# A change to a kernel

A Trainium2 kernel in raw Bass. Each change is traced through the code before it is run; then its result is given, and at the end why.

## The inputs

From the reference program:

~~~python
kernel_name = 'mk_perceiver_d1_seqx_r2_171e0f'
~~~

The reference program's inputs, by name, type and shape:

~~~text
x: float32 [16, 64, 512]
ctx_1024: float32 [16, 1601, 512]
L0_xattn_Wq: float32 [512, 512]
L0_xattn_Wk: float32 [512, 512]
L0_xattn_Wv: float32 [512, 512]
L0_xattn_Wp: float32 [512, 512]
L0_xattn_bp: float32 [512]
L0_attn_Wq: float32 [512, 512]
L0_attn_bq: float32 [512]
L0_attn_Wk: float32 [512, 512]
L0_attn_bk: float32 [512]
L0_attn_Wv: float32 [512, 512]
L0_attn_bv: float32 [512]
L0_attn_Wo: float32 [512, 512]
L0_attn_bo: float32 [512]
L0_ffn_W_fc: float32 [2048, 512]
L0_ffn_W_proj: float32 [512, 2048]
~~~

## The kernel

This version passes the check below. Parts that the changes do not touch are left out, as marked.

~~~python
import numpy as np
import concourse.bass as bass
from concourse import mybir
from contextlib import ExitStack
F32 = mybir.dt.float32
F32R = mybir.dt.float32r
ALU = mybir.AluOpType
ACT = mybir.ActivationFunctionType
AX = mybir.AxisListType
B, N, M, D = 16, 64, 1601, 512
H, DH = 16, 32
FF = 2048
P = 128
DC = D // P
MP = M + M % 2
TOK = B * N
TT = TOK // P
JT = -(-M // P)
JL = M - (JT - 1) * P
KW = 402
KC = -(-MP // KW)
KWL = MP - (KC - 1) * KW
NBLK = H * DH // P
PAIRS = H // 2
TG = -(-JT // 2)
RING = 3
PT_RING = 4
# ... lines 28 to 57 stand in the diff
assert NU % RING == 0
PV_CREDIT, EXP_CREDIT, O_CREDIT, S_CREDIT, ST_CREDIT = 8, 2, 1, 1, 16
PV_N = NBLK * TG
def kchunk(c):
    return c * KW, KW if c < KC - 1 else KWL
def jtile(t):
    return P if t < JT - 1 else JL
def prologue(nc, x, wq, wk, wv, q_dram, wk_s, wv_s, ident):
    ctx = ExitStack()
    with ctx:
        sb = lambda n, s, d=F32: ctx.enter_context(nc.sbuf_tensor(n, s, d))
        sem = lambda n: ctx.enter_context(nc.semaphore(n))
        xs = sb("p_x", [P, TT, D])
        xn = sb("p_xn", [P, TT, D])
        xnT = sb("p_xnT", [P, DC, TOK])
        wq_sb = sb("p_wq", [P, DC, D])
        wraw = sb("p_wraw", [P, 2, DC, D])
        qs = sb("p_q", [P, NBLK, 2, TOK], F32R)
        stats = sb("p_stats", [P, TT, 6])
        mv = sb("p_mv", [P, TT, 2])
        ve = sb("p_ve", [P, 5, TT])
        ps = [ctx.enter_context(nc.psum_tensor(f"p_ps{i}", [P, 512], F32)) for i in range(4)]
        x_in, wq_in, w_in = sem("p_x_in"), sem("p_wq_in"), sem("p_w_in")
        ident_ok, ln_step, root_ok, xn_ok = sem("p_ident"), sem("p_ln_step"), sem("p_root"), sem("p_xn")
        xt_ps, xt_ok, q_ps, q_hi, q_lo, q_out = (sem("p_xt_ps"), sem("p_xt_ok"), sem("p_q_ps"),
                                                 sem("p_q_hi"), sem("p_q_lo"), sem("p_q_out"))
        w_hi, w_lo = sem("p_w_hi"), sem("p_w_lo")
        block = ctx.enter_context(nc.Block())
        @block.sync
        def _(sp):
            sp.dma_start(xs[:], x.rearrange("(t p) d -> p t d", p=P)).then_inc(x_in, 16)
            sp.dma_start(wq_sb[:], wq.rearrange("(c p) e -> p c e", p=P)).then_inc(wq_in, 16)
            sp.dma_start(wraw[:, 0], wk.rearrange("(c p) e -> p c e", p=P)).then_inc(w_in, 16)
            sp.dma_start(wraw[:, 1], wv.rearrange("(c p) e -> p c e", p=P)).then_inc(w_in, 16)
            sp.wait_ge(q_lo, NBLK * 2)
# ... lines 93 to 95 left out
        def _(pool):
            pool.memset(ident[:], 0.0).then_inc(ident_ok, 1)
            pool.wait_ge(ident_ok, 1)
            pool.affine_select(out=ident[:], in_=ident[:], compare_op=ALU.not_equal, fill=1.0, base=0,
                               pattern=[[-1, P]], channel_multiplier=1).then_inc(ident_ok, 1)
        @block.vector
        def _(dve):
# ... lines 103 to 113 left out
            dve.reciprocal(ve[:, 2, :], ve[:, 1, :]).then_inc(ln_step, 1)
            dve.wait_ge(ln_step, step + 2)
            dve.tensor_tensor(ve[:, 3, :], ve[:, 2, :], ve[:, 2, :], ALU.mult).then_inc(ln_step, 1)
            dve.wait_ge(ln_step, step + 3)
            dve.tensor_tensor(ve[:, 4, :], ve[:, 3, :], ve[:, 0, :], ALU.mult).then_inc(ln_step, 1)
            dve.wait_ge(ln_step, step + 4)
            dve.tensor_scalar(ve[:, 3, :], ve[:, 4, :], -0.5, 1.5, ALU.mult, ALU.add).then_inc(ln_step, 1)
            dve.wait_ge(ln_step, step + 5)
            dve.tensor_tensor(ve[:, 4, :], ve[:, 2, :], ve[:, 3, :], ALU.mult).then_inc(ln_step, 1)
            dve.wait_ge(ln_step, step + 6)
            for t in range(TT):
                dve.tensor_scalar(xn[:, t, :], xs[:, t, :], mv[:, t, 0:1], ve[:, 4, t:t + 1],
                                  ALU.subtract, ALU.mult).then_inc(xn_ok, 1)
            for w, dst in enumerate((wk_s, wv_s)):
                dve.wait_ge(w_hi, w + 1)
                dve.tensor_tensor(dst[:, 1], wraw[:, w], dst[:, 0].bitcast(F32), ALU.subtract).then_inc(w_lo, 1)
            for n in range(NBLK * 2):
# ... lines 131 to 136 left out
        def _(act):
            act.wait_ge(ln_step, 2 * TT + 1)
            act.activation(ve[:, 1, :], ve[:, 0, :], ACT.Sqrt).then_inc(root_ok, 1)
            for w, dst in enumerate((wk_s, wv_s)):
                act.wait_ge(w_in, 32)
                act.activation(dst[:, 0], wraw[:, w], ACT.Copy).then_inc(w_hi, 1)
            for t in range(TT):
                act.wait_ge(xt_ps, t + 1)
                act.activation(xnT[:, :, t * P:(t + 1) * P],
                               ps[t % 4][:].rearrange("p (c q) -> p c q", c=DC), ACT.Copy).then_inc(xt_ok, 1)
            for n in range(NBLK * 2):
                i, half = n // 2, n % 2
                act.wait_ge(q_ps, n + 1)
                act.activation(qs[:, i, 0, half * 512:half * 512 + 512], ps[n % 4][:], ACT.Copy).then_inc(q_hi, 1)
        @block.tensor
        def _(pe):
            pe.wait_ge(ident_ok, 2)
            for t in range(TT):
# ... lines 155 to 157 left out
                for c in range(DC):
                    mm = pe.transpose(ps[t % 4][:, c * P:(c + 1) * P], xn[:, t, c * P:(c + 1) * P], ident[:])
                mm.then_inc(xt_ps, 1)
            pe.wait_ge(wq_in, 16)
            pe.wait_ge(xt_ok, TT)
            for n in range(NBLK * 2):
                i, half = n // 2, n % 2
                if n >= 4:
                    pe.wait_ge(q_lo, n - 3)
                for c in range(DC):
                    mm = pe.matmul(ps[n % 4][:], wq_sb[:, c, i * P:(i + 1) * P],
                                   xnT[:, c, half * 512:half * 512 + 512], start=(c == 0), stop=(c == DC - 1))
                mm.then_inc(q_ps, 1)
def cross_attention(nc, yT, q_dram, o_dram, wk_s, wv_s, ident):
    ctx = ExitStack()
    with ctx:
        sb = lambda n, s, d=F32: ctx.enter_context(nc.sbuf_tensor(n, s, d))
        sem = lambda n: ctx.enter_context(nc.semaphore(n))
        y_raw = sb("y_raw", [P, 2, MP])
        y_hi = sb("y_hi", [P, DC, MP], F32R)
        y_lo = sb("y_lo", [P, DC, MP], F32R)
        k_s = sb("k_s", [P, 2, 2, MP], F32R)
        v_sb = sb("v_sb", [P, JT, D])
        q_s = sb("q_s", [P, 2, NBLK * 2, P], F32R)
        prob = sb("prob", [P, P_RING, MP])
        pT = sb("pT", [P, PT_RING, 512])
        o_sb = sb("o_sb", [P, NBLK, N])
        peak = sb("peak", [P, 2, 4])
        total = sb("total", [P, 2, 4])
        s_ps = ctx.enter_context(nc.psum_tensor("s_ps", [P, KC * 512], F32))
        ring = [ctx.enter_context(nc.psum_tensor(f"ring{i}", [P, 512], F32)) for i in range(RING)]
        o_ps = ctx.enter_context(nc.psum_tensor("o_ps", [P, N], F32))
# ... lines 190 to 195 stand in the diff
        peak_step = sem("peak_step")
        bias_ok, exp_ok, norm_ok = sem("bias_ok"), sem("exp_ok"), sem("norm_ok")
# ... lines 198 to 211 stand in the diff
        def bank(u):
            return ring[(FIRST + u) % RING]
        @block.sync
        def _(sp):
            sp.sem_inc(o_stored, ST_CREDIT)
            def load(batch, c):
                sp.dma_start(y_raw[:, c % 2, :],
                             yT[bass.ds(batch, 1), c].rearrange("a p m -> (a p) m")).then_inc(y_in[c % 2], 16)
            def load_q(batch):
                for k in range(4):
                    for second in range(2):
                        g = 2 * second + k % 2
                        sp.dma_start(
                            q_s[k * DH:(k + 1) * DH, second, :, (k % 2) * N:(k % 2 + 1) * N].bitcast(F32),
                            q_dram[g * DH:(g + 1) * DH, :, bass.ds(batch * N, N)]).then_inc(q_in, 16)
            for c in range(DC):
                if c >= 2:
                    sp.wait_ge(y_lo_ok, c - 1)
                load(0, c)
            sp.wait_ge(q_zero, 1)
            load_q(0)
            def store(batch):
                sp.wait_ge(o_out, O_CREDIT + NBLK * (batch + 1))
                sp.dma_start(o_dram[:, :, bass.ds(batch * N, N)], o_sb[:]).then_inc(o_stored, 16)
            with sp.Fori(0, B - 1) as b:
                for c in range(DC):
                    sp.wait_ge(y_lo_ok, DC * (b + 1) + c - 1)
                    load(b + 1, c)
                sp.wait_ge(s_full, S_CREDIT + 2 * PAIRS * (b + 1))
                load_q(b + 1)
                store(b)
            store(B - 1)
# ... lines 244 to 272 stand in the diff
                                m = jtile(t)
# ... lines 274 to 288 stand in the diff
                        act.wait_ge(bias_ok, pair + 1)
                        dst = prob[:, p % P_RING, :]
                        act.activation(dst[:, 0:3 * KW].rearrange("p (c k) -> p c k", c=3),
                                       s_v[:, 0:3, 0:KW], ACT.Exp, bias=peak[:, p % 2, 2:3], scale=SCALE,
                                       accum_out=total[:, p % 2, 0:1]).then_inc(exp_ok, 1)
# ... lines 294 to 323 stand in the diff
        @block.vector
        def _(dve):
            def split(batch, c):
                dve.wait_ge(y_hi_ok, DC * batch + c + 1)
                dve.tensor_tensor(y_lo[:, c, :], y_raw[:, c % 2, :], y_hi[:, c, :].bitcast(F32),
                                  ALU.subtract).then_inc(y_lo_ok, 1)
            def empty_k(src, act_count, i, c):
                at, w = kchunk(c)
                dve.wait_ge(act_out, act_count)
                k0, k1 = k_s[:, i % 2, 0, at:at + w], k_s[:, i % 2, 1, at:at + w]
                dve.tensor_tensor(k0[64:P], src[0:64, 0:w], k0[0:64].bitcast(F32), ALU.subtract)
                dve.tensor_tensor(k1[0:64], src[64:P, 0:w], k1[64:P].bitcast(F32),
                                  ALU.subtract).then_inc(dve_out, 1)
            def run(batch, order, units):
                u = 0
# ... lines 339 to 345 stand in the diff
                                m = jtile(t)
# ... lines 347 to 360 stand in the diff
                        dve.tensor_reduce(peak[:, p % 2, 1:2], s_v[:, 3, 0:M - 3 * KW], AX.X,
                                          ALU.max).then_inc(peak_step, 1)
                        dve.wait_ge(peak_step, small + 2)
                        dve.tensor_scalar(peak[:, p % 2, 2:3], peak[:, p % 2, 0:1], peak[:, p % 2, 1:2],
# ... lines 365 to 385 stand in the diff
                                dve.tensor_copy(pT[0:m, (TG * i + g) % PT_RING, 0:w],
                                                bank(u)[0:m, 0:w]).then_inc(dve_out, 1)
                            u += 1
            for c in range(DC):
                split(0, c)
            for c in range(KC):
                empty_k(ring[c % RING], c + 1, 0, c)
            with dve.Fori(0, B - 1) as b:
                run(b, STEADY, UNITS)
            run(B - 1, LAST, LAST_UNITS)
        @block.tensor
        def _(pe):
            def three(out, left, right, rows, cols):
                for c in range(DC):
                    for n, (a, b) in enumerate(((0, 0), (1, 0), (0, 1))):
                        mm = pe.matmul(out, left(a, c), right(b, c),
                                       start=(c == 0 and n == 0), stop=(c == DC - 1 and n == 2))
                return mm
            y_part = (y_hi, y_lo)
            def project_k(out, i, c):
                at, w = kchunk(c)
                return three(out[:, 0:w], lambda a, d: wk_s[:, a, d, i * P:(i + 1) * P],
                             lambda a, d: y_part[a][:, d, at:at + w], P, w)
            def project_v(out, t):
                m = jtile(t)
                return three(out[0:m, :], lambda a, d: y_part[a][:, d, t * P:t * P + m],
                             lambda a, d: wv_s[:, a, d, :], m, D)
            def scores(batch, p):
                pair = PAIRS * batch + p
                for c in range(KC):
                    at, w = kchunk(c)
                    if c == 0:
                        pe.wait_ge(exp_ok, EXP_CREDIT + 2 * pair - 1)
                    if c == KC - 1:
                        pe.wait_ge(exp_ok, EXP_CREDIT + 2 * pair)
                    for part in range(2):
                        mm = pe.matmul(s_v[:, c, 0:w], q_s[:, p % 2, p // 2 * 2 + part, :],
                                       k_s[:, (p // 2) % 2, p % 2, at:at + w], start=(part == 0), stop=(part == 1))
                    if c >= KC - 2:
                        mm.then_inc(s_full, 1)
            def run(batch, order, units):
                u = 0
                number = {(x[0], x[1]): n for n, x in enumerate(units)}
                for step in order:
                    if step[0] == "V":
                        pe.wait_ge(y_lo_ok, DC * (batch + 1))
                        for t in range(JT):
                            emptied(pe, batch, units, u - RING)
# ... lines 434 to 487 stand in the diff
            for c in range(KC):
                if c >= RING:
                    pe.wait_ge(dve_out, c - RING + 1)
                project_k(ring[c % RING], 0, c).then_inc(full, 1)
            pe.wait_ge(dve_out, KC)
            with pe.Fori(0, B - 1) as b:
                run(b, STEADY, UNITS)
            run(B - 1, LAST, LAST_UNITS)
def three_passes(pe, out, left, right):
    for c in range(DC):
        for n, (a, b) in enumerate(((0, 0), (1, 0), (0, 1))):
            mm = pe.matmul(out, left(a, c), right(b, c),
                           start=(c == 0 and n == 0), stop=(c == DC - 1 and n == 2))
    return mm
def project_and_norm(nc, tag, left, w, x, xnT, rows, ident, load=None, split_hi=None, split_lo=None,
                     ready=None, bias=None):
    ctx = ExitStack()
    with ctx:
        sb = lambda n, s, d=F32: ctx.enter_context(nc.sbuf_tensor(f"{tag}_{n}", s, d))
        sem = lambda n: ctx.enter_context(nc.semaphore(f"{tag}_{n}"))
        stats, mv = sb("stats", [P, TT, 6]), sb("mv", [P, TT, 2])
        ve = sb("ve", [P, 5, TT])
        bank = [ctx.enter_context(nc.psum_tensor(f"{tag}_ps{i}", [P, 512], F32)) for i in range(8)]
        biased, added, step, var_ok, root_ok = sem("biased"), sem("added"), sem("step"), sem("var"), sem("root")
        xn_ok, full, turned, hi_ok, lo_ok = sem("xn_ok"), sem("full"), sem("turned"), sem("hi_ok"), sem("lo_ok")
        block = ctx.enter_context(nc.Block())
        xn = rows.rearrange("p (t d) -> p t d", t=TT)
        HALF = TT // 2
        @block.sync
        def _(sp):
# ... lines 518 to 520 left out
        def _(pool):
            bias(pool, biased)
        @block.vector
        def _(dve):
# ... lines 525 to 527 left out
            for half in range(2):
                tiles = range(half * HALF, (half + 1) * HALF)
                for t in tiles:
                    dve.wait_ge(biased, t + 1)
                    dve.wait_ge(full, t + 1)
                    dve.tensor_tensor(x[:, t, :], bank[t % 4][:], x[:, t, :], ALU.add).then_inc(added, 1)
# ... lines 534 to 537 left out
                first = n - HALF
                for k, t in enumerate(tiles):
                    dve.wait_ge(step, first + k + 1)
                    dve.bn_aggr(mv[:, t, :], stats[:, t, :]).then_inc(step, 1)
                    n += 1
                at = slice(half * HALF, (half + 1) * HALF)
                dve.wait_ge(step, n)
                dve.tensor_scalar_add(ve[:, 0, at], mv[:, at, 1], EPS).then_inc(var_ok, 1)
                dve.wait_ge(root_ok, half + 1)
                dve.reciprocal(ve[:, 2, at], ve[:, 1, at]).then_inc(step, 1)
                n += 1
                for out, a, b in ((3, 2, 2), (4, 3, 0)):
                    dve.wait_ge(step, n)
                    dve.tensor_tensor(ve[:, out, at], ve[:, a, at], ve[:, b, at], ALU.mult).then_inc(step, 1)
                    n += 1
                dve.wait_ge(step, n)
                dve.tensor_scalar(ve[:, 3, at], ve[:, 4, at], -0.5, 1.5, ALU.mult, ALU.add).then_inc(step, 1)
                n += 1
                dve.wait_ge(step, n)
                dve.tensor_tensor(ve[:, 4, at], ve[:, 2, at], ve[:, 3, at], ALU.mult).then_inc(step, 1)
                n += 1
                dve.wait_ge(step, n)
                for t in tiles:
                    dve.tensor_scalar(xn[:, t, :], x[:, t, :], mv[:, t, 0:1], ve[:, 4, t:t + 1],
                                      ALU.subtract, ALU.mult).then_inc(xn_ok, 1)
            for t in range(TT):
                dve.wait_ge(hi_ok, t + 1)
                dve.tensor_tensor(xnT[:, 1, :, t * P:(t + 1) * P],
                                  bank[4 + t % 4][:].rearrange("p (c q) -> p c q", c=DC),
                                  xnT[:, 0, :, t * P:(t + 1) * P].bitcast(F32), ALU.subtract).then_inc(lo_ok, 1)
        @block.scalar
        def _(act):
            if split_hi:
                split_hi(act)
            for half in range(2):
                at = slice(half * HALF, (half + 1) * HALF)
                act.wait_ge(var_ok, half + 1)
                act.activation(ve[:, 1, at], ve[:, 0, at], ACT.Sqrt).then_inc(root_ok, 1)
            for t in range(TT):
                act.wait_ge(turned, t + 1)
                act.activation(xnT[:, 0, :, t * P:(t + 1) * P],
                               bank[4 + t % 4][:].rearrange("p (c q) -> p c q", c=DC),
                               ACT.Copy).then_inc(hi_ok, 1)
        @block.tensor
        def _(pe):
            if ready:
                ready(pe)
            for t in range(TT):
                if t >= 4:
                    pe.wait_ge(added, t - 3)
                three_passes(pe, bank[t % 4][:], lambda a, c: left[:, a, c, t * P:(t + 1) * P],
                             lambda a, c: w[:, a, c, :]).then_inc(full, 1)
            for t in range(TT):
# ... lines 591 to 593 left out
                for c in range(DC):
                    mm = pe.transpose(bank[4 + t % 4][:, c * P:(c + 1) * P], xn[:, t, c * P:(c + 1) * P], ident[:])
                mm.then_inc(turned, 1)
def cross_output(nc, x, o_dram, wp, bp, att, x_sb, xnT, w_raw, w_in, attn_w, ident):
    ctx = ExitStack()
    with ctx:
        rows = ctx.enter_context(nc.sbuf_tensor("co_rows", [P, TT * D], F32))
# ... lines 601 to 603 left out
        sem = lambda n: ctx.enter_context(nc.semaphore(n))
        wp_in, o_in, x_in, bp_in = sem("wp_in"), sem("o_in"), sem("x_in"), sem("bp_in")
        split_up, split_low = sem("co_split_hi"), sem("co_split_lo")
        o_raw = rows[:].rearrange("p (c t) -> p c t", c=DC)
        def load(sp):
# ... lines 609 to 612 left out
            for n, w in enumerate(attn_w):
                sp.dma_start(w_raw[:, n], w.rearrange("(c p) e -> p c e", p=P)).then_inc(w_in[n], 16)
        def split_hi(act):
            act.wait_ge(wp_in, 16)
            act.activation(wp_s[:, 0], wp_raw[:], ACT.Copy).then_inc(split_up, 1)
            act.wait_ge(o_in, 16)
            for c in range(DC):
                act.activation(att[:, 0, c, :], o_raw[:, c, :], ACT.Copy).then_inc(split_up, 1)
# ... lines 621 to 634 left out
        project_and_norm(nc, "co", att, wp_s, x_sb, xnT, rows[:], ident, load, split_hi, split_lo, ready, bias)
def qkv(nc, xnT, w_raw, w_in, bq, bk, bv, qT, kT, v_sb):
    ctx = ExitStack()
    with ctx:
        sb = lambda n, s, d=F32: ctx.enter_context(nc.sbuf_tensor(n, s, d))
        sem = lambda n: ctx.enter_context(nc.semaphore(n))
        w_s = sb("aw_s", [P, 3, 2, DC, D], F32R)
        b_col = sb("b_col", [P, 2, NBLK])
        bv_sb = sb("bv_sb", [P, D])
        bank = [ctx.enter_context(nc.psum_tensor(f"qkv_ps{i}", [P, 512], F32)) for i in range(8)]
        b_in, bv_in, hi_ok, lo_ok = sem("b_in"), sem("bv_in"), sem("aw_hi"), sem("aw_lo")
        full, qk_out, v_out = sem("qkv_full"), sem("qk_out"), sem("v_out")
        block = ctx.enter_context(nc.Block())
        QK = 2 * NBLK * 2
        @block.sync
        def _(sp):
            for n, b in enumerate((bq, bk)):
# ... lines 652 to 654 left out
        def _(act):
            for n in range(3):
                act.wait_ge(w_in[n], 16)
                act.activation(w_s[:, n, 0], w_raw[:, n], ACT.Copy).then_inc(hi_ok, 1)
            act.wait_ge(b_in, 32)
            for u in range(QK):
                n, i, half = u // 8, u // 2 % NBLK, u % 2
                act.wait_ge(full, u + 1)
                act.activation((qT, kT)[n][:, i, half * 512:(half + 1) * 512], bank[u % 8][:], ACT.Identity,
                               bias=b_col[:, n, i:i + 1]).then_inc(qk_out, 1)
        @block.vector
        def _(dve):
# ... lines 667 to 671 left out
            for t in range(TT):
                dve.wait_ge(full, QK + t + 1)
                dve.tensor_tensor(v_sb[:, t, :], bank[(QK + t) % 8][:], bv_sb[:], ALU.add).then_inc(v_out, 1)
        @block.tensor
        def _(pe):
            for u in range(QK):
                n, i, half = u // 8, u // 2 % NBLK, u % 2
# ... lines 679 to 681 left out
                three_passes(pe, bank[u % 8][:], lambda a, c: w_s[:, n, a, c, i * P:(i + 1) * P],
                             lambda a, c: xnT[:, a, c, half * 512:(half + 1) * 512]).then_inc(full, 1)
            pe.wait_ge(lo_ok, 3)
            for t in range(TT):
                pe.wait_ge(qk_out, QK - 7 + t)
                three_passes(pe, bank[(QK + t) % 8][:], lambda a, c: xnT[:, a, c, t * P:(t + 1) * P],
                             lambda a, c: w_s[:, 2, a, c, :]).then_inc(full, 1)
def self_attention(nc, qT, kT, v_sb, alibi, wo, att, wo_s, ident):
    ctx = ExitStack()
    with ctx:
        sb = lambda n, s, d=F32: ctx.enter_context(nc.sbuf_tensor(n, s, d))
        sem = lambda n: ctx.enter_context(nc.semaphore(n))
        wo_raw = sb("wo_raw", [P, DC, D])
        al_sb = sb("al_sb", [P, 4, 4 * N])
        sc = sb("sc", [P, 2, H, N])
        ex = sb("ex", [P, 2, H, N])
        pr = sb("pr", [P, 2, H * N])
        pT = sb("sa_pT", [P, 2, H, N])
        small = sb("sa_small", [P, 2, 3, H])
        s_ps = ctx.enter_context(nc.psum_tensor("sa_s", [P, 4, 512], F32))
        t_ps = [ctx.enter_context(nc.psum_tensor(f"sa_t{i}", [P, 4, 2, N], F32)) for i in range(2)]
        o_ps = ctx.enter_context(nc.psum_tensor("sa_o", [P, 2, 512], F32))
        al_in, wo_in, wo_hi, wo_lo = sem("al_in"), sem("wo_in"), sem("wo_hi"), sem("wo_lo")
        s_full, s_out, max_ok, sub_ok, exp_ok = sem("sa_s_full"), sem("sa_s_out"), sem("sa_max"), sem("sa_sub"), sem("sa_exp")
        sum_ok, rec_ok, pr_ok = sem("sa_sum"), sem("sa_rec"), sem("sa_pr")
        turned, pT_act, pT_dve, pv_ok, o_hi, o_lo = (sem("sa_turned"), sem("sa_pT_act"), sem("sa_pT_dve"),
                                                     sem("sa_pv"), sem("sa_o_hi"), sem("sa_o_lo"))
        block = ctx.enter_context(nc.Block())
        @block.sync
        def _(sp):
            sp.dma_start(al_sb[:].rearrange("p g k -> p (g k)"), alibi.broadcast_to((P, H * N))).then_inc(al_in, 16)
            sp.dma_start(wo_raw[:], wo.rearrange("(c p) e -> p c e", p=P)).then_inc(wo_in, 16)
        @block.gpsimd
        def _(pool):
            for t in range(TT + 1):
                if t < TT:
# ... lines 718 to 721 left out
                    pool.tensor_tensor(ex[:, k], sc[:, k], small[:, k, 0, :].unsqueeze(2).broadcast_to((P, H, N)),
                                       ALU.subtract).then_inc(sub_ok, 1)
                if t >= 1:
# ... lines 725 to 728 left out
                    pool.tensor_tensor(pr[:, k].rearrange("p (h n) -> p h n", h=H), ex[:, k],
                                       small[:, k, 2, :].unsqueeze(2).broadcast_to((P, H, N)),
                                       ALU.mult).then_inc(pr_ok, 1)
        def turned_blocks(t, n):
            for a in range(2):
                for b in range(2):
                    yield (pT[b * N:(b + 1) * N, t % 2, 8 * n + a:8 * n + 8:2, :],
                           t_ps[n][a * N:(a + 1) * N, :, b, :])
        @block.vector
        def _(dve):
            dve.wait_ge(al_in, 16)
            def soft(t):
                k = t % 2
                dve.wait_ge(s_full, t + 1)
                if t >= 2:
                    dve.wait_ge(sub_ok, t - 1)
                dve.scalar_tensor_tensor(sc[:, k].rearrange("p (g i) n -> p g (i n)", g=4), s_ps[:, :, 0:4 * N],
                                         SCALE, al_sb[:], ALU.mult, ALU.add).then_inc(s_out, 1)
                dve.wait_ge(s_out, t + 1)
                dve.tensor_reduce(small[:, k, 0, :], sc[:, k], AX.X, ALU.max).then_inc(max_ok, 1)
            def normal(t):
# ... lines 750 to 753 left out
                dve.tensor_reduce(small[:, k, 1, :], ex[:, k], AX.X, ALU.add).then_inc(sum_ok, 1)
                dve.wait_ge(sum_ok, t + 1)
                dve.reciprocal(small[:, k, 2, :], small[:, k, 1, :]).then_inc(rec_ok, 1)
            def turn(t):
                for n in range(2):
                    dve.wait_ge(turned, 2 * t + n + 1)
                    dve.wait_ge(pT_act, 2 * t + n + 1)
                    if t >= 2:
                        dve.wait_ge(pv_ok, t - 1)
# ... lines 763 to 765 left out
            def low(t):
                dve.wait_ge(o_hi, t + 1)
                dst = att[:, :, :, t * P:(t + 1) * P].rearrange("p s i (b q) -> p s b i q", b=2)
                src = o_ps[:, :, 0:4 * N].rearrange("p b (i q) -> p b i q", i=4)
# ... lines 770 to 785 left out
        def _(act):
            act.wait_ge(wo_in, 16)
            act.activation(wo_s[:, 0], wo_raw[:], ACT.Copy).then_inc(wo_hi, 1)
            for t in range(TT + 2):
                if t >= 2:
# ... lines 791 to 800 left out
                    src = o_ps[:, :, 0:4 * N].rearrange("p b (i q) -> p b i q", i=4)
# ... lines 802 to 808 left out
        def _(pe):
            def scores(t):
                if t >= 1:
                    pe.wait_ge(s_out, t)
                for i in range(4):
                    for g in range(4):
                        rows = slice(g * DH, (g + 1) * DH)
                        for b in range(2):
                            at = slice(t * P + b * N, t * P + (b + 1) * N)
                            mm = pe.matmul(s_ps[b * N:(b + 1) * N, g, i * N:(i + 1) * N], qT[rows, i, at],
                                           kT[rows, i, at], start=True, stop=True)
                mm.then_inc(s_full, 1)
            def transposes(t):
                pe.wait_ge(pr_ok, t + 1)
                for n in range(2):
                    if t >= 1:
                        pe.wait_ge(pT_dve, 2 * t + n - 1)
                    for j in range(4):
                        mm = pe.transpose(t_ps[n][:, j].rearrange("p b q -> p (b q)"),
                                          pr[:, t % 2, (4 * n + j) * P:(4 * n + j + 1) * P], ident[:])
                    mm.then_inc(turned, 1)
            def weigh(t):
                pe.wait_ge(pT_dve, 2 * t + 2)
                if t >= 1:
                    pe.wait_ge(o_lo, t)
                for b in range(2):
                    rows = slice(b * N, (b + 1) * N)
                    for i in range(4):
                        for g in range(4):
                            mm = pe.matmul(o_ps[g * DH:(g + 1) * DH, b, i * N:(i + 1) * N],
                                           v_sb[rows, t, (4 * i + g) * DH:(4 * i + g + 1) * DH],
                                           pT[rows, t % 2, 4 * g + i, :], start=True, stop=True)
                mm.then_inc(pv_ok, 1)
# ... lines 842 to 847 left out
def feed_forward(nc, x_sb, xnT, w_ffn, out):
# ... lines 849 to 852 left out
    with ctx:
        sb = lambda n, s, d=F32: ctx.enter_context(nc.sbuf_tensor(n, s, d))
        sem = lambda n: ctx.enter_context(nc.semaphore(n))
        RAW, WS, HS, HB = 4, 3, 3, 3
# ... lines 857 to 863 left out
        y_ps = [ctx.enter_context(nc.psum_tensor(f"f_y{i}", [P, 512], F32)) for i in range(4)]
# ... lines 865 to 868 left out
        y_part, y_out, spike, done, stored = (sem("f_y_part"), sem("f_y_out"), sem("f_spike"), sem("f_done"),
# ... lines 870 to 873 left out
        def _(sp):
# ... lines 875 to 883 left out
        def _(act):
# ... lines 885 to 906 left out
        def _(dve):
# ... lines 908 to 915 left out
            def spikes(t):
# ... lines 917 to 919 left out
                mem, new = y, m0
                for step in range(1, STEPS):
# ... lines 922 to 929 left out
                    mem, new = nxt, new
                    new = m1 if mem is m0 else m0
# ... lines 932 to 949 left out
        def _(pe):
# ... lines 951 to 958 left out
            def project(n):
# ... lines 960 to 963 left out
                for k in range(4):
                    for m, (a, b) in enumerate(((0, 0), (1, 0), (0, 1))):
                        mm = pe.matmul(y_ps[k][:], h_s[:, n % HS, a, k * P:(k + 1) * P], w_s[:, n % WS, b, D:2 * D],
# ... lines 967 to 973 left out
def perceiver(nc, x, yT, xwq, xwk, xwv, xwp, xbp, awq, abq, awk, abk, awv, abv, awo, abo, w_ffn, alibi,
              out, q_dram, o_dram):
    ctx = ExitStack()
    with ctx:
        sb = lambda n, s, d=F32: ctx.enter_context(nc.sbuf_tensor(n, s, d))
        ident = sb("ident", [P, P])
        with nc.sbuf_tensor("wk_s", [P, 2, DC, D], F32R) as wk_s, nc.sbuf_tensor("wv_s", [P, 2, DC, D], F32R) as wv_s:
# ... lines 981 to 985 left out
        with ExitStack() as inner:
            qT = inner.enter_context(nc.sbuf_tensor("qT", [P, NBLK, TOK], F32))
            kT = inner.enter_context(nc.sbuf_tensor("kT", [P, NBLK, TOK], F32))
            v_sb = inner.enter_context(nc.sbuf_tensor("v_self", [P, TT, D], F32))
            w_in = [inner.enter_context(nc.semaphore(f"aw_in{n}")) for n in range(3)]
            with nc.sbuf_tensor("aw_raw", [P, 3, DC, D], F32) as w_raw:
# ... lines 992 to 995 left out
            with nc.sbuf_tensor("so_rows", [P, TT * D], F32) as rows, nc.sbuf_tensor("bo_sb", [P, D], F32) as bo_sb, \
                    nc.semaphore("bo_in") as bo_in:
# ... lines 998 to 1038 left out
~~~

## The check

Each version is built for the chip and then run in the instruction-level simulator with its race detector on. The run must end, and the outputs must be finite and agree with the reference within bounds. A version can fail by a data race, a semaphore race, a deadlock, NaN or inf, wrong values, a read of memory that it has not written, or a refusal by the build. The simulator fills memory that was never written with NaN and refuses most reads of bytes that still belong to an earlier tile. The race detector takes semaphore waits and drains, with what follows from them, as order. Queue order serves between TensorE's matmuls and transposes, except in the row-tile case below; on another engine it does not order a compute instruction's write after an earlier compute instruction's read, whatever the distance. It also counts as data races, when nothing orders them, two engines on one PSUM bank and 32-partition quadrant, reads included; two matmuls from different row tiles of one tiling mode into one bank and quadrant; and two Pool instructions in which different Q7 cores both read or both write the same 16 partitions, the cores being counted from each operand's start partition. A wait on an engine's compute instruction covers its earlier compute instructions. Most reads of SBUF or PSUM bytes last written under another tensor's name are refused, padding included.

## Change 1, to the kernel above

~~~diff
--- before.py
+++ after.py
@@ -28,30 +28,36 @@
 P_RING = 4
 SCALE = float(DH) ** -0.5
 EPS = 1e-5
-STEADY = [("V",), ("S", 0), ("K", 1, 0, 2), ("N", 0), ("S", 1), ("K", 1, 2, 4), ("N", 1), ("S", 2),
-          ("T", 0), ("N", 2), ("S", 3), ("K", 2, 0, 4), ("N", 3), ("S", 4), ("K", 3, 0, 4), ("N", 4),
-          ("S", 5), ("Y", 0), ("T", 1), ("N", 5), ("Y", 1), ("S", 6), ("Y", 2), ("T", 2), ("N", 6),
-          ("Y", 3), ("S", 7), ("K", 4, 0, 4), ("N", 7), ("T", 3)]
+STEADY = [("V",),
+          ("S", 0), ("K", 1, 0), ("E", 0), ("K", 1, 1), ("N", 0), ("K", 1, 2),
+          ("S", 1), ("K", 1, 3), ("E", 1), ("K", 2, 0), ("N", 1), ("K", 2, 1),
+          ("S", 2), ("K", 2, 2), ("E", 2), ("T", 0, 0, "ddd"), ("N", 2), ("K", 2, 3),
+          ("S", 3), ("T", 0, 3, "aaa"), ("E", 3), ("T", 0, 6, "d"), ("K", 3, 0), ("F", 0), ("O", 0), ("N", 3),
+          ("S", 4), ("K", 3, 1), ("E", 4), ("K", 3, 2), ("N", 4), ("K", 3, 3),
+          ("S", 5), ("T", 1, 0, "aaa"), ("E", 5), ("T", 1, 3, "ddd"), ("Y", 0), ("T", 1, 6, "a"), ("N", 5),
+          ("S", 6), ("F", 1), ("O", 1), ("T", 2, 0, "aaa"), ("Y", 1), ("E", 6), ("T", 2, 3, "ddd"), ("Y", 2),
+          ("T", 2, 6, "a"), ("N", 6),
+          ("S", 7), ("F", 2), ("O", 2), ("Y", 3), ("K", 4, 0), ("E", 7), ("K", 4, 1), ("N", 7), ("K", 4, 2),
+          ("T", 3, 0, "adadada"), ("K", 4, 3), ("F", 3), ("O", 3)]
 LAST = [s for s in STEADY if s[0] != "Y" and s[:2] != ("K", 4)]
-def ring_units(order, act, dve):
-    units = []
+def ring_units(order):
+    units, act, dve = [], 0, 0
     for step in order:
         if step[0] == "V":
-            new = [("V", t) for t in range(JT)]
+            new = [("V", t, "ad"[t % 2]) for t in range(JT)]
         elif step[0] == "K":
-            new = [("K", (step[1], c)) for c in range(step[2], step[3])]
+            new = [("K", step[1:], "d")]
         elif step[0] == "T":
-            new = [("T", (step[1], g)) for g in range(TG)]
+            new = [("T", (step[1], step[2] + n), by) for n, by in enumerate(step[3])]
         else:
             continue
-        for kind, index in new:
-            by = "dve" if kind == "K" or len(units) % 2 else "act"
-            act += kind == "K" or by == "act"
-            dve += by == "dve"
+        for kind, index, by in new:
+            act += kind == "K" or by == "a"
+            dve += by == "d"
             units.append((kind, index, by, act, dve))
     return units
-UNITS = ring_units(STEADY, 0, 0)
-LAST_UNITS = ring_units(LAST, 0, 0)
+UNITS = ring_units(STEADY)
+LAST_UNITS = ring_units(LAST)
 NU = len(UNITS)
 ACT_N, DVE_N = UNITS[-1][3], UNITS[-1][4]
 FIRST = KC
@@ -190,6 +196,7 @@
         s_v = s_ps[:].rearrange("p (c k) -> p c k", c=KC)
         y_in = [sem("y_in0"), sem("y_in1")]
         y_hi_ok, y_lo_ok, q_zero, q_in = sem("y_hi_ok"), sem("y_lo_ok"), sem("q_zero"), sem("q_in")
+        sum_ok = sem("sum_ok")
         full = sem("ring_full")
         act_out, dve_out = sem("ring_act_out"), sem("ring_dve_out")
         s_full = sem("scores_full")
@@ -198,14 +205,11 @@
         pv_ok = sem("pv_ok")
         o_out, o_stored = sem("o_out"), sem("o_stored")
         block = ctx.enter_context(nc.Block())
-        def per_batch(batch, units):
-            return {(kind, index): (u, by, FIRST + batch * ACT_N + a, FIRST + batch * DVE_N + d)
-                    for u, (kind, index, by, a, d) in enumerate(units)}
         def emptied(eng, batch, units, u):
             _, _, by, a, d = units[u] if u >= 0 else UNITS[u]
             if u < 0:
                 a, d = a - ACT_N, d - DVE_N
-            if by == "act":
+            if by == "a":
                 eng.wait_ge(act_out, FIRST + batch * ACT_N + a)
             else:
                 eng.wait_ge(dve_out, FIRST + batch * DVE_N + d)
@@ -244,29 +248,45 @@
             sp.wait_ge(o_stored, ST_CREDIT + 16 * B)
         @block.gpsimd
         def _(pool):
+            def settle():
+                pool.wait_ge(q_zero, 1)
+            def split(batch, c):
+                pool.wait_ge(y_in[c % 2], 16 * (2 * batch + c // 2 + 1))
+                settle()
+                pool.tensor_scalar(y_hi[:, c, :], y_raw[:, c % 2, :], 1.0, 1.0, ALU.mult,
+                                   ALU.mult).then_inc(y_hi_ok, 1)
+            def run(batch, order, units):
+                last = max(n for n, x in enumerate(units) if x[0] == "K" and x[1][0] == NBLK - 1)
+                for step in order:
+                    if step[0] == "N":
+                        p = step[1]
+                        pool.wait_ge(sum_ok, PAIRS * batch + p + 1)
+                        settle()
+                        pool.tensor_scalar(prob[:, p % P_RING, 0:M], prob[:, p % P_RING, 0:M],
+                                           total[:, p % 2, 3:4], 1.0, ALU.mult, ALU.mult).then_inc(norm_ok, 1)
+                    elif step[0] == "Y":
+                        if step[1] == 0:
+                            pool.wait_ge(full, FIRST + NU * batch + last + 1)
+                        split(batch + 1, step[1])
             pool.memset(q_s[:].bitcast(F32), 0.0).then_inc(q_zero, 1)
+            with pool.Fori(0, B - 1) as b:
+                run(b, STEADY, UNITS)
+            run(B - 1, LAST, LAST_UNITS)
         @block.scalar
         def _(act):
             act.sem_inc(exp_ok, EXP_CREDIT)
             act.sem_inc(o_out, O_CREDIT)
-            def split(batch, c):
-                act.wait_ge(y_in[c % 2], 16 * (2 * batch + c // 2 + 1))
-                act.activation(y_hi[:, c, :], y_raw[:, c % 2, :], ACT.Copy).then_inc(y_hi_ok, 1)
-            def empty_k(unit_no, i, c):
+            def empty_k(unit_no, src, i, c):
                 at, w = kchunk(c)
                 act.wait_ge(full, unit_no + 1)
-                src = bank_of(unit_no)
                 act.activation(k_s[0:64, i % 2, 0, at:at + w], src[0:64, 0:w], ACT.Copy)
                 act.activation(k_s[64:P, i % 2, 1, at:at + w], src[64:P, 0:w], ACT.Copy).then_inc(act_out, 1)
-            def bank_of(_):
-                return current[0]
-            current = [None]
             def run(batch, order, units):
                 u = 0
                 for step in order:
                     if step[0] == "V":
                         for t in range(JT):
-                            if units[u][2] == "act":
+                            if units[u][2] == "a":
                                 if t < 2:
                                     act.wait_ge(pv_ok, PV_CREDIT + PV_N * batch)
                                 act.wait_ge(full, FIRST + NU * batch + u + 1)
@@ -274,15 +294,12 @@
                                 act.activation(v_sb[0:m, t, :], bank(u)[0:m, :], ACT.Copy).then_inc(act_out, 1)
                             u += 1
                     elif step[0] == "K":
-                        _, i, c0, c1 = step
-                        if c0 == 0:
-                            done = {1: 0, 2: 4, 3: 8, 4: 12}[i]
-                            act.wait_ge(s_full, S_CREDIT + 2 * PAIRS * batch + done)
-                        for c in range(c0, c1):
-                            current[0] = bank(u)
-                            empty_k(FIRST + NU * batch + u, i, c)
-                            u += 1
-                    elif step[0] == "S":
+                        _, i, c = step
+                        if c == 0:
+                            act.wait_ge(s_full, S_CREDIT + 2 * PAIRS * batch + 4 * (i - 1))
+                        empty_k(FIRST + NU * batch + u, bank(u), i, c)
+                        u += 1
+                    elif step[0] == "E":
                         p = step[1]
                         pair = PAIRS * batch + p
                         act.wait_ge(pv_ok, PV_CREDIT + PV_N * batch + TG * (p // 2 - 1))
@@ -294,30 +311,27 @@
                         act.activation(dst[:, 3 * KW:M], s_v[:, 3, 0:M - 3 * KW], ACT.Exp,
                                        bias=peak[:, p % 2, 2:3], scale=SCALE,
                                        accum_out=total[:, p % 2, 1:2]).then_inc(exp_ok, 1)
-                    elif step[0] == "Y":
-                        if step[1] == 0:
-                            last = max(n for n, x in enumerate(units) if x[0] == "K" and x[1][0] == 3)
-                            act.wait_ge(full, FIRST + NU * batch + last + 1)
-                        split(batch + 1, step[1])
                     elif step[0] == "T":
-                        i = step[1]
-                        for g in range(TG):
-                            if units[u][2] == "act":
+                        _, i, g0, by = step
+                        for g in range(g0, g0 + len(by)):
+                            if units[u][2] == "a":
                                 act.wait_ge(pv_ok, PV_CREDIT + PV_N * batch + TG * i + g - PT_RING + 1)
                                 act.wait_ge(full, FIRST + NU * batch + u + 1)
                                 m, w = (P, 512) if g < TG - 1 else (JL, 256)
                                 act.activation(pT[0:m, (TG * i + g) % PT_RING, 0:w], bank(u)[0:m, 0:w],
                                                ACT.Copy).then_inc(act_out, 1)
                             u += 1
+                    elif step[0] == "O":
+                        i = step[1]
                         act.wait_ge(pv_ok, PV_CREDIT + PV_N * batch + TG * (i + 1))
                         if i == 0:
                             act.wait_ge(o_stored, ST_CREDIT + 16 * batch)
                         act.activation(o_sb[:, i, :], o_ps[:], ACT.Copy).then_inc(o_out, 1)
             for c in range(DC):
-                split(0, c)
+                act.wait_ge(y_in[c % 2], 16 * (c // 2 + 1))
+                act.activation(y_hi[:, c, :], y_raw[:, c % 2, :], ACT.Copy).then_inc(y_hi_ok, 1)
             for c in range(KC):
-                current[0] = ring[c % RING]
-                empty_k(c, 0, c)
+                empty_k(c, ring[c % RING], 0, c)
             with act.Fori(0, B - 1) as b:
                 run(b, STEADY, UNITS)
             run(B - 1, LAST, LAST_UNITS)
@@ -339,7 +353,7 @@
                 for step in order:
                     if step[0] == "V":
                         for t in range(JT):
-                            if units[u][2] == "dve":
+                            if units[u][2] == "d":
                                 if t < 2:
                                     dve.wait_ge(pv_ok, PV_CREDIT + PV_N * batch)
                                 dve.wait_ge(full, FIRST + NU * batch + u + 1)
@@ -347,14 +361,13 @@
                                 dve.tensor_copy(v_sb[0:m, t, :], bank(u)[0:m, :]).then_inc(dve_out, 1)
                             u += 1
                     elif step[0] == "K":
-                        _, i, c0, c1 = step
-                        for c in range(c0, c1):
-                            empty_k(bank(u), FIRST + batch * ACT_N + units[u][3], i, c)
-                            u += 1
+                        _, i, c = step
+                        empty_k(bank(u), FIRST + batch * ACT_N + units[u][3], i, c)
+                        u += 1
                     elif step[0] == "S":
                         p = step[1]
                         done = S_CREDIT + 2 * (PAIRS * batch + p)
-                        small = 4 * (PAIRS * batch + p)
+                        small = 3 * (PAIRS * batch + p)
                         dve.wait_ge(s_full, done + 1)
                         dve.tensor_reduce(peak[:, p % 2, 0:1], s_v[:, 0:3, 0:KW], AX.XY, ALU.max).then_inc(peak_step, 1)
                         dve.wait_ge(s_full, done + 2)
@@ -365,21 +378,18 @@
                                           -SCALE, ALU.max, ALU.mult).then_inc(bias_ok, 1)
                     elif step[0] == "N":
                         p = step[1]
-                        small = 4 * (PAIRS * batch + p)
+                        small = 3 * (PAIRS * batch + p)
                         dve.wait_ge(exp_ok, EXP_CREDIT + 2 * (PAIRS * batch + p) + 2)
                         dve.tensor_tensor(total[:, p % 2, 2:3], total[:, p % 2, 0:1], total[:, p % 2, 1:2],
                                           ALU.add).then_inc(peak_step, 1)
                         dve.wait_ge(peak_step, small + 3)
-                        dve.reciprocal(total[:, p % 2, 3:4], total[:, p % 2, 2:3]).then_inc(peak_step, 1)
-                        dve.wait_ge(peak_step, small + 4)
-                        dve.tensor_scalar(prob[:, p % P_RING, 0:M], prob[:, p % P_RING, 0:M],
-                                          total[:, p % 2, 3:4], None, ALU.mult).then_inc(norm_ok, 1)
+                        dve.reciprocal(total[:, p % 2, 3:4], total[:, p % 2, 2:3]).then_inc(sum_ok, 1)
                     elif step[0] == "Y":
                         split(batch + 1, step[1])
                     elif step[0] == "T":
-                        i = step[1]
-                        for g in range(TG):
-                            if units[u][2] == "dve":
+                        _, i, g0, by = step
+                        for g in range(g0, g0 + len(by)):
+                            if units[u][2] == "d":
                                 dve.wait_ge(pv_ok, PV_CREDIT + PV_N * batch + TG * i + g - PT_RING + 1)
                                 dve.wait_ge(full, FIRST + NU * batch + u + 1)
                                 m, w = (P, 512) if g < TG - 1 else (JL, 256)
@@ -434,54 +444,53 @@
                             project_v(bank(u), t).then_inc(full, 1)
                             u += 1
                     elif step[0] == "K":
-                        _, i, c0, c1 = step
-                        if i == NBLK:
+                        _, i, c = step
+                        if i == NBLK and c == 0:
                             pe.wait_ge(y_lo_ok, DC * (batch + 2))
-                        for c in range(c0, c1):
-                            emptied(pe, batch, units, u - RING)
-                            project_k(bank(u), i % NBLK, c).then_inc(full, 1)
-                            u += 1
+                        emptied(pe, batch, units, u - RING)
+                        project_k(bank(u), i % NBLK, c).then_inc(full, 1)
+                        u += 1
                     elif step[0] == "S":
                         p = step[1]
                         if p == 0:
                             pe.wait_ge(q_in, 128 * (batch + 1))
-                            behind = DVE_N - UNITS[NU - TG - 1][4]
-                            pe.wait_ge(dve_out, FIRST + DVE_N * batch - behind)
+                            emptied(pe, batch, units, block0_keys - NU)
                         elif p % 2 == 0:
-                            d = units[number["K", (p // 2, KC - 1)]][4]
-                            pe.wait_ge(dve_out, FIRST + DVE_N * batch + d)
+                            emptied(pe, batch, units, number["K", (p // 2, KC - 1)])
                         scores(batch, p)
                     elif step[0] == "T":
-                        i = step[1]
-                        first = u
-                        pe.wait_ge(norm_ok, PAIRS * batch + 2 * i + 2)
-                        for g in range(TG + 2):
-                            if g < TG:
-                                emptied(pe, batch, units, u - RING)
-                                for k, t in enumerate(range(2 * g, min(2 * g + 2, JT))):
-                                    m = jtile(t)
-                                    for second in range(2):
-                                        at = k * 256 + second * P
-                                        mm = pe.transpose(
-                                            bank(u)[0:m, at:at + P],
-                                            prob[:, (2 * i + second) % P_RING, t * P:t * P + m], ident[:])
-                                mm.then_inc(full, 1)
-                                u += 1
+                        _, i, g0, by = step
+                        if g0 == 0:
+                            pe.wait_ge(norm_ok, PAIRS * batch + 2 * i + 2)
+                        for g in range(g0, g0 + len(by)):
+                            emptied(pe, batch, units, u - RING)
+                            for k, t in enumerate(range(2 * g, min(2 * g + 2, JT))):
+                                m = jtile(t)
+                                for second in range(2):
+                                    at = k * 256 + second * P
+                                    mm = pe.transpose(bank(u)[0:m, at:at + P],
+                                                      prob[:, (2 * i + second) % P_RING, t * P:t * P + m], ident[:])
+                            mm.then_inc(full, 1)
+                            u += 1
                             if g >= 2:
-                                h = g - 2
-                                if h == 0:
-                                    pe.wait_ge(o_out, O_CREDIT + NBLK * batch + i)
-                                emptied(pe, batch, units, first + h)
-                                for k, t in enumerate(range(2 * h, min(2 * h + 2, JT))):
-                                    m = jtile(t)
-                                    for head in range(4):
-                                        at = k * 256 + head * N
-                                        mm = pe.matmul(
-                                            o_ps[head * DH:(head + 1) * DH, :],
-                                            v_sb[0:m, t, (4 * i + head) * DH:(4 * i + head + 1) * DH],
-                                            pT[0:m, (TG * i + h) % PT_RING, at:at + N],
-                                            start=(t == 0), stop=(t == JT - 1))
-                                mm.then_inc(pv_ok, 1)
+                                weigh(batch, units, number, i, g - 2)
+                    elif step[0] == "F":
+                        weigh(batch, units, number, step[1], TG - 2)
+                        weigh(batch, units, number, step[1], TG - 1)
+            def weigh(batch, units, number, i, g):
+                if g == 0:
+                    pe.wait_ge(o_out, O_CREDIT + NBLK * batch + i)
+                emptied(pe, batch, units, number["T", (i, g)])
+                for k, t in enumerate(range(2 * g, min(2 * g + 2, JT))):
+                    m = jtile(t)
+                    for head in range(4):
+                        at = k * 256 + head * N
+                        mm = pe.matmul(o_ps[head * DH:(head + 1) * DH, :],
+                                       v_sb[0:m, t, (4 * i + head) * DH:(4 * i + head + 1) * DH],
+                                       pT[0:m, (TG * i + g) % PT_RING, at:at + N],
+                                       start=(t == 0), stop=(t == JT - 1))
+                mm.then_inc(pv_ok, 1)
+            block0_keys = max(n for n, x in enumerate(UNITS) if x[0] == "K")
             pe.sem_inc(pv_ok, PV_CREDIT)
             pe.sem_inc(s_full, S_CREDIT)
             pe.wait_ge(y_lo_ok, DC)
~~~

### Trace

1. The hunks in order.
 - Step lists: STEADY/LAST are cut into single K chunks, separate "S" and "E", T pieces with an engine letter, and "F"/"O". `ring_units` takes the engine from the step.
 - `sum_ok` is a new semaphore. `per_batch` goes.
 - Pool: gains `split` for y_hi from batch 1 on, and the prob normalisation.
 - ACT: loses steady-state y_hi splits; exp moves to "E"; o_ps evacuation moves to "O".
 - DVE: K is one chunk; `small` is 3 per pair; the reciprocal raises `sum_ok`; the multiply of prob leaves DVE.
 - PE: waits go through `emptied`; `weigh` is split out; "F" does the last two groups.

2. Counts. JT=13, KC=4, TG=7, NBLK=4, P_RING=4. STEADY has 13 V, 16 K and T strings of 3+3+1, 3+3+1, 3+3+1 and 7, so NU=57 and `assert NU % RING == 0` holds. FIRST=4, and bank(u)=ring[(4+u)%3] continues from chunk 3 in ring[0] to ring[1].

3. PE's `emptied(pe, batch, units, block0_keys - NU)`: the last K unit is K(4,3), u=56, so the index is -1, and `UNITS[-1]` with d−DVE_N gives dve_out ≥ 4 in batch 0, met by the prologue's four chunks. In LAST, negative u still reads UNITS. Units 0 to 2 look at -3 to -1 in the same way. `weigh` and `block0_keys` are bound before `run` is called. Closed.

4. Could the order deadlock? T(0,0,"ddd"): PE waits norm_ok ≥ 8b+2, which Pool gives after sum_ok 1 and 2, raised by DVE in N0 and N1, both earlier on DVE. At T(0,4), ACT needs pv_ok ≥ 8+28b+1; weigh(0) was issued at g=2. At g=6, pv_ok needs 3 and weigh(2) runs at g=4. F0 runs groups 5 and 6, then ACT's O0 waits for 7. E4 waits pv_ok 8+28b+7, also after F0. Weigh(0) of block 1 waits o_out 1+4b+1, given by O0. Pool's Y0 waits for K(3,3), issued before S5, and K(4,0) waits y_lo_ok after Y3. No cycle appears.

5. y_hi on Pool: `pool.wait_ge(full, FIRST + NU * batch + last + 1)` covers PE's reads of y_hi up to K(3,3), and DVE's earlier read of y_hi is behind PE's y_lo_ok wait. y_raw arrives under y_in. Operands are all SBUF, so Pool's lack of a PSUM port is not touched. Closed.

6. prob: the Pool write follows ACT's exp through exp_ok, DVE's add, peak_step ≥ small+3, the reciprocal and sum_ok. PE's transposes wait norm_ok ≥ 8b+2i+2. ACT's next write in slot p%4 waits pv_ok ≥ 8+28b+7(p//2−1): for p=4, all block 0 groups, whose transposes precede them. Ordered.

7. peak: S raises peak_step twice and N once, S0 N0 S1 N1, so 1, 2, 3 then 4, 5, 6: `small = 3 * (...)` matches. DVE's S(p) overwrites peak[p%2] after N(p−2) waited for the exps that read it. s_ps: PE's next scores wait exp_ok. Both close.

8. total[:, p%2, 3:4] now has a reader on another engine: Pool reads it in `total[:, p % 2, 3:4], 1.0, ALU.mult`. DVE writes it again two pairs later in `dve.reciprocal(total[:, p % 2, 3:4], ...).then_inc(sum_ok, 1)`. Formerly the multiply was on DVE too. What orders Pool's N(p−2) read before DVE's N(p) write? DVE has no direct wait on norm_ok, so an indirect path is needed, such as one through a full wait on a T unit.
 - N2 against N0: DVE runs T(0,0,"ddd") before N2; its full wait follows PE's norm_ok ≥ 8b+2. Ordered.
 - N3 against N1: the same norm_ok 2 covers it.
 - N5 against N3: T(1,3,"ddd") precedes N5, norm_ok 4. Ordered.
 - N6 and N7: T(2,3,"ddd") precedes both, norm_ok 6. Ordered.
 - Next batch's N0 and N1: T3's d units, norm_ok 8.
 - N4 against N2: needs norm_ok ≥ 8b+3, carried only by T(1,0), which stands after S5. N4 stands before S5 in every stream.

9. Hunt for another path to N4. DVE between N3 and N4 runs S4, K(3,1), K(3,2). S4 waits s_full; PE's `scores` waits only exp_ok, and the S step for p=4 waits on K(2,3). The K units wait act_out, which comes from ACT's copies behind full and s_full. N4 waits exp_ok 2+2(8b+4)+2; ACT's E4 waits pv_ok 8+28b+7 (block 0) and bias_ok 8b+5 (DVE). Block 0's PE work waited norm_ok 8b+2 only. Earlier DVE T(0,6,"d") and F0 add nothing above 2. Pool's other signal, y_hi_ok, comes from Y0, after N4. SP's loads concern y and q. These sequences are printed in full for the S, E, N, K and T arms, and none waits for Pool's N2 of this batch.

10. So Pool may still be reading total[:, 0, 3:4] for pair 2 when DVE writes it for pair 4, as far as waits go. Both ranges are the same four bytes on 128 partitions. The Trainium skill's overview says engines run independently and synchronise only through semaphores, so a long time gap gives no order. Does sum_ok help? It goes from DVE to Pool, covering write-then-read, not read-then-write. The pair is open in every batch.

11. The other slot words: ACT writes total 0 and 1 in E(p); DVE read them in N(p−2), and bias_ok of S(p) covers that earlier DVE instruction. Word 2 is DVE's own, under peak_step. pT slots are guarded by pv_ok, and o_ps by o_out. k_s: K(i,0) waits s_full 1+16b+4(i−1), the scores of the block that last used the slot. No further fault.

12. Forecast: the build should go through, with no deadlock and right values likely, since Pool would usually finish N2 long before N4. The detector goes by waits, and the read of total by Pool's N2 and its overwrite by DVE's N4 are unordered from batch 0 on. A data race is expected as the first failure.

Verdict before the run: it fails with a data race (chance of passing: 8 in 100).

### Result

The version failed with a data race.

~~~text
RaceCondition: Single-core race (core 0)
WRITE(total) without proper synchronization with prior op READ(total) which is Pool instruction #12, but this WRITE is only synchronized with Pool instructions through #11.
Prior Instruction I-397 :  PL TensorScalarPtr wait:S[q_zero]>=1 out=[dt.float32@prob_set+3204:[[6408, 128], [1, 1601]]] in=[dt.float32@prob_set+3204:[[6408, 128], [1, 1601]], dt.float32@total_set+3:[[8, 128], [1, 1]], 1] op0=AluOpType.mult reverse0=False op1=AluOpType.mult reverse1=False apply_transpose=False is_tensor_scalar_addr=False is_scalar_tensor_tensor=False is_tensor_tensor_scan=False negate_second_output=False  update:S[norm_ok]++1
Current Instruction I-1224 : DVE Reciprocal wait:S[peak_step]>=R[DVE_tmp_1221] out=[dt.float32@total_set+3:[[8, 128], [1, 1]]] in=[dt.float32@total_set+2:[[8, 128], [1, 1]]]  update:S[sum_ok]++1
~~~

## Trying a fix

Step 8 of the trace found this. Pool I-397 is `TensorScalarPtr` #12 reading `total_set+3`; DVE I-1224 is the `Reciprocal` writing it, synchronized with Pool only through #11. The repair must make DVE's N(p) wait for Pool's N(p-2); pairs 0 and 1 are covered by T3.

~~~diff
--- before.py
+++ after.py
@@ -384,4 +384,6 @@
                                           ALU.add).then_inc(peak_step, 1)
                         dve.wait_ge(peak_step, small + 3)
+                        if p >= 2:
+                            dve.wait_ge(norm_ok, PAIRS * batch + p - 1)
                         dve.reciprocal(total[:, p % 2, 3:4], total[:, p % 2, 2:3]).then_inc(sum_ok, 1)
                     elif step[0] == "Y":
~~~

Pool raises `norm_ok` once per pair, so 8b+p-1 is exactly N(p-2) done; for N4 that is 8b+3. Pool's N(p-2) needs only a `sum_ok` that DVE raised earlier, and Pool's Y0 before N5 needs work that precedes N7 on DVE, so no cycle arises. The guard avoids a negative count in batch 0. What remains is a second race hidden behind this one, which the recount of prob, y_hi, k_s and pT does not show. Chance of passing: 88 in 100.

The patched version passed the check.

The run confirms that the added wait removes the reported race, with no deadlock and right values under the check; the patched version was not run on a chip. It cures the fault: DVE's N4 now waits for 8b+3. By step 8, the waits at p=2, 3, 5, 6 and 7 repeat order already present. Given up is N4's reciprocal overlapping Pool's N2; the change otherwise stays whole.

## Why change 1 failed

The deciding rule, in the Trainium skill's overview, is that engines are ordered only through semaphores. `sum_ok` orders only DVE's write before Pool's read. In the passing kernel the multiply was on DVE, and the later `peak_step` wait covered it.

A chip is exposed too: a late Pool would scale pair 2 by pair 4's reciprocal (not run).

The trace in hindsight. Step 8 decided it by listing each reuse of the word, and step 9 closed the search for another path to N4; both hold. NU=57 and `peak_step` at 3 per pair also recount.

The trace named no second fault, and the patched version met none. The failing run does not settle step 4's claim of no cycle or step 12's "right values likely"; the patched version, which keeps the same step order, passed the check. No deciding step rested on left-out lines.

To carry over. When the last reader of reused memory, even one word, moves to another engine, look for order from that reader to the next writer of those bytes, and test it at every trip of the unrolled order, since indirect waits may cover every pair but one.
